# A change to a kernel

A Trainium2 kernel in Tile for eight cores. Each change is traced through the code before it is run; then its result is given, and at the end why.

## The inputs

From the reference program:

~~~python
kernel_name = 'mk_prb_d1_jaxref_r4_476f96'
~~~

The reference program's inputs, by name, type and shape, before any split over the cores:

~~~text
L0_attn_u: bfloat16 [1, 2048, 512]
L0_attn_in_proj_w: bfloat16 [2320, 512]
L0_attn_conv_w: bfloat16 [1280, 4]
L0_attn_conv_b: bfloat16 [1280]
L0_attn_dt_bias: bfloat16 [16]
L0_attn_A_log: bfloat16 [16]
L0_attn_D_skip: bfloat16 [16]
L0_attn_norm_w: bfloat16 [1024]
L0_attn_out_proj_w: bfloat16 [512, 1024]
L0_ffn_w_gate_router: bfloat16 [8, 512]
L0_ffn_w_gate_proj: bfloat16 [8, 192, 512]
L0_ffn_w_up_proj: bfloat16 [8, 192, 512]
L0_ffn_w_down_proj: bfloat16 [8, 512, 192]
~~~

## The kernel

This version passes the check below.

~~~python
import ml_dtypes
import numpy as np
from concourse import bass, mybir
from concourse.libnrt import (
    PhysicalAddress,
    get_dma_mask_from_physical,
    logical_to_physical_core_id,
)
bf16 = mybir.dt.bfloat16
f32 = mybir.dt.float32
u32 = mybir.dt.uint32
ET = mybir.EngineType
AF = mybir.ActivationFunctionType
OP = mybir.AluOpType
GROUPS = [list(range(8))]
PSUM = bass.MemoryType.PSUM
def input_shard_spec():
    return {}
def phys_of(arm, r):
    lg = arm.logical - arm.logical % 8 + r
    return logical_to_physical_core_id(lg, arm.node_id_4, trn_type="TRN2")
def consts():
    i = np.arange(128)
    cb = np.zeros((128, 648), np.float32)
    cb[:, 0:128] = np.eye(128)
    cb[:, 128:256] = 1.0 / 512
    cb[:, 256:384] = i[:, None] <= i[None, :]
    cb[:, 384:512] = 1.0
    cb[:, 512:640] = i[:, None] > i[None, :]
    cb[:, 640:648] = np.arange(8)
    flag = np.ones((8, 128), np.float32)
    flag[0] = 0.0
    return cb.astype(ml_dtypes.bfloat16), flag
def kernel(tc, ins, outs):
    nc = tc.nc
    V, S, G, T, SP = nc.vector, nc.scalar, nc.gpsimd, nc.tensor, nc.sync
    x = ins["L0_attn_u"][0]
    win = ins["L0_attn_in_proj_w"]
    out = outs[0][0]
    cbn, flagn = consts()
    cb_d = nc.inline_tensor(cbn, name="cb_d")
    flag_d = nc.inline_tensor(flagn, name="flag_d")
    with (
        tc.sbuf_pool(name="sb", bufs=1) as sb,
        tc.sbuf_pool(name="wk", bufs=3) as wk,
        tc.tile_pool(name="dram", bufs=1, space=bass.MemoryType.DRAM) as dr,
        tc.tile_pool(name="ps", bufs=4, space=PSUM) as ps,
        tc.tile_pool(name="pst", bufs=2, space=PSUM) as pst,
        tc.tile_pool(name="acc", bufs=2, space=PSUM) as accp,
        tc.manual_schedule(engines={ET.Activation, ET.DVE, ET.Pool, ET.PE, ET.SP}),
    ):
        S.preload_act_table_set("natural_log_exp_and_others")
        pid = SP.partition_id()
        cb = sb.tile([128, 648], bf16, name="cb")
        G.dma_start(out=cb[:], in_=cb_d[:])
        ident, o512, tri, ones, upp = (cb[:, i * 128 : i * 128 + 128] for i in range(5))
        iota8 = cb[:, 640:648]
        xT = sb.tile([128, 4, 272], bf16, name="xT")
        SP.dma_start_transpose(out=xT[:, :, 16:272], in_=x[bass.ds(pid * 256, 256), :])
        apid = S.partition_id()
        hx = sb.tile([12, 128], bf16, name="hx")
        S.dma_start(out=hx[:], in_=x[bass.ds(((apid + 7) % 8) * 256 + 253, 3), :].rearrange("t (k p) -> (t k) p", p=128))
        flag = sb.tile([128, 1], f32, name="flag")
        S.dma_start(out=flag[:], in_=flag_d[bass.ds(apid, 1), :].rearrange("a p -> p a"))
        rows = sb.tile([10, 768], bf16, name="rows")
        G.dma_start(out=rows[:, 0:512], in_=ins["L0_attn_conv_w"].rearrange("(m p) k -> m (p k)", p=128))
        G.dma_start(out=rows[:, 512:640], in_=ins["L0_attn_conv_b"].rearrange("(m p) -> m p", p=128))
        G.dma_start(out=rows[0:8, 640:768], in_=ins["L0_attn_norm_w"].rearrange("(m p) -> m p", p=128))
        bcl = sb.tile([128, 3, 16], bf16, name="bcl")
        for i, n in enumerate(["L0_attn_dt_bias", "L0_attn_A_log", "L0_attn_D_skip"]):
            G.dma_start(out=bcl[:, i, :], in_=ins[n][None, :].to_broadcast([128, 16]))
        wr = sb.tile([8, 512], bf16, name="wr")
        G.dma_start(out=wr[:], in_=ins["L0_ffn_w_gate_router"][:])
        def wT(name, src, r0, r1):
            t = sb.tile([128, 4, r1 - r0], bf16, name=name)
            SP.dma_start_transpose(out=t[:], in_=src[r0:r1, :])
            return t
        W1 = wT("W1", win, 2048, 2320)
        WX = [wT(f"WX{i}", win, 1024 + 512 * i, 1536 + 512 * i) for i in range(2)]
        WZ = wT("WZ", win, 0, 1024)
        xres = sb.tile([128, 2, 512], bf16, name="xres")
        wg_f = ins["L0_ffn_w_gate_proj"].rearrange("e f d -> (e f) d")
        wu_f = ins["L0_ffn_w_up_proj"].rearrange("e f d -> (e f) d")
        WG, WU = [], []
        for i in range(2):
            WG.append(wT(f"WG{i}", wg_f, 768 * i, 768 * i + 768))
            WU.append(wT(f"WU{i}", wu_f, 768 * i, 768 * i + 768))
        wd_f = ins["L0_ffn_w_down_proj"].rearrange("e d f -> (e d) f")
        WDA = sb.tile([128, 8, 512], bf16, name="WDA")
        SP.dma_start_transpose(out=WDA[:].rearrange("p e d -> p (e d)")[:, None, :], in_=wd_f[:, 0:128])
        WDB = sb.tile([128, 8, 512], bf16, name="WDB")
        SP.dma_start_transpose(out=WDB[:].rearrange("p e d -> p (e d)")[:, None, :], in_=wd_f[:, 64:192])
        WO = sb.tile([128, 8, 512], bf16, name="WO")
        SP.dma_start(out=xres[:], in_=x[bass.ds(pid * 256, 256), :].rearrange("(t p) d -> p t d", p=128))
        def pe_warm(n):
            for i in range(n):
                T.matmul(wps[:], lhsT=warm[:, 0:128], rhs=warm[:], start=True, stop=True)
        warm = sb.tile([128, 512], bf16, name="warm")
        V.memset(warm[:], 0.0)
        epsc = sb.tile([128, 1], f32, name="epsc")
        V.memset(epsc[:], 1e-5)
        mhalf = sb.tile([128, 1], f32, name="mhalf")
        V.memset(mhalf[:], -0.5)
        wps = accp.tile([128, 512], f32, tag="acc", name="wps")
        pe_warm(7)
        cwp = pst.tile([128, 40], bf16, tag="t", name="cwp")
        for k in range(4):
            T.transpose(cwp[:, k * 10 : k * 10 + 10], rows[:, k:512:4], ident[0:10, 0:10])
        pe_warm(1)
        cwf = sb.tile([128, 40], f32, name="cwf")
        V.tensor_copy(out=cwf[:], in_=cwp[:])
        dg = sb.tile([128, 10, 4, 128], bf16, name="dg")
        def mkdg(m, eng):
            for k in range(4):
                c = cwf[:, k * 10 + m : k * 10 + m + 1]
                if eng is S:
                    S.activation(out=dg[:, m, k, :], in_=ident, func=AF.Copy, scale=c)
                else:
                    eng.tensor_scalar(out=dg[:, m, k, :], in0=ident, scalar1=c, scalar2=1.0, op0=OP.mult, op1=OP.mult)
        hxp = pst.tile([128, 12], bf16, tag="t", name="hxp")
        T.transpose(hxp[:], hx[:], ident[0:12, 0:12])
        V.tensor_scalar(out=xT[:, :, 13:16], in0=hxp[:].rearrange("p (t k) -> p k t", t=3), scalar1=flag[:, 0:1], scalar2=None, op0=OP.mult)
        pe_warm(1)
        mean_ps = ps.tile([128, 512], f32, tag="mm", name="mean_ps")
        for k in range(4):
            T.matmul(mean_ps[:, 0:259], lhsT=o512, rhs=xT[:, k, 13:272], start=k == 0, stop=k == 3)
        mkdg(7, S)
        for m in (8, 9, 0, 1):
            mkdg(m, G)
        pe_warm(3)
        xc = sb.tile([128, 4, 259], bf16, name="xc")
        sq = sb.tile([128, 4, 259], bf16, name="sq")
        for k in range(4):
            V.tensor_tensor(out=xc[:, k, :], in0=xT[:, k, 13:272], in1=mean_ps[:, 0:259], op=OP.subtract)
            S.activation(out=sq[:, k, :], in_=xc[:, k, :], func=AF.Square)
        var_ps = ps.tile([128, 512], f32, tag="mm", name="var_ps")
        for k in range(4):
            T.matmul(var_ps[:, 0:259], lhsT=o512, rhs=sq[:, k, :], start=k == 0, stop=k == 3)
        vt_ps = pst.tile([128, 512], f32, tag="t", name="vt_ps")
        for tt in range(2):
            for k in range(4):
                T.matmul(vt_ps[:, tt : tt + 1], lhsT=sq[:, k, 3 + tt * 128 : 131 + tt * 128], rhs=o512[:, 0:1], start=k == 0, stop=k == 3)
        dps = pst.tile([128, 512], f32, tag="t", name="dps")
        for tt in range(2):
            for k in range(4):
                T.matmul(dps[:, tt * 16 : tt * 16 + 16], lhsT=xc[:, k, 3 + tt * 128 : 131 + tt * 128], rhs=W1[:, k, 256:272], start=k == 0, stop=k == 3)
        rstd = sb.tile([128, 259], f32, name="rstd")
        rtok = sb.tile([128, 2], f32, name="rtok")
        S.activation(out=rtok[:], in_=vt_ps[:, 0:2], func=AF.Ln, bias=epsc[:, 0:1])
        S.activation(out=rtok[:], in_=rtok[:], func=AF.Exp, scale=-0.5)
        S.activation(out=rstd[:], in_=var_ps[:, 0:259], func=AF.Ln, bias=epsc[:, 0:1])
        S.activation(out=rstd[:], in_=rstd[:], func=AF.Exp, scale=-0.5)
        xn = sb.tile([128, 4, 256], bf16, name="xn")
        for m in (5, 6):
            mkdg(m, V)
        raw = sb.tile([128, 10, 259], bf16, name="raw")
        def inproj(m):
            w, c = (W1, (m - 8) * 128) if m >= 8 else (WX[m // 4], (m % 4) * 128)
            p = accp.tile([128, 512], f32, tag="acc", name="ipp")
            for k in range(4):
                T.matmul(p[:, 0:259], lhsT=w[:, k, c : c + 128], rhs=xc[:, k, :], start=k == 0, stop=k == 3)
            return p
        def evac(m, p):
            V.tensor_tensor(out=raw[:, m, :], in0=p[:, 0:259], in1=rstd[:], op=OP.mult)
        bcf = sb.tile([128, 2, 16], f32, name="bcf")
        V.tensor_copy(out=bcf[:], in_=bcl[:, 0:2, :])
        eA = sb.tile([128, 16], f32, name="eA")
        S.activation(out=eA[:], in_=bcf[:, 1, :], func=AF.Exp)
        dv = sb.tile([128, 8, 32], f32, name="dv")
        u_, a_, dt_, cs_, w2_, w2p, r2, dec_ = (dv[:, i, :] for i in range(8))
        def th(a):
            return a.rearrange("p (t h) -> p t h", t=2)
        for tt in range(2):
            V.scalar_tensor_tensor(out=u_[:, tt * 16 : tt * 16 + 16], in0=dps[:, tt * 16 : tt * 16 + 16], scalar=rtok[:, tt : tt + 1], in1=bcf[:, 0, :], op0=OP.mult, op1=OP.add)
        V.scalar_tensor_tensor(out=a_, in0=u_, scalar=-1.0, in1=u_, op0=OP.mult, op1=OP.max)
        S.activation(out=a_, in_=a_, func=AF.Exp, scale=-1.0)
        S.activation(out=a_, in_=a_, func=AF.Ln, bias=1.0)
        p8 = inproj(8)
        p9 = inproj(9)
        evac(8, p8)
        V.scalar_tensor_tensor(out=dt_, in0=u_, scalar=0.0, in1=a_, op0=OP.max, op1=OP.add)
        dA = sb.tile([128, 32], f32, name="dA")
        V.scalar_tensor_tensor(out=th(dA[:]), in0=th(dt_), scalar=-1.0, in1=eA[:].unsqueeze(1).to_broadcast([128, 2, 16]), op0=OP.mult, op1=OP.mult)
        dAb = sb.tile([128, 32], bf16, name="dAb")
        V.tensor_copy(out=dAb[:], in_=dA[:])
        E = [sb.tile([128, 16, 128], bf16, name=f"E{i}") for i in range(2)]
        def dus(tt, q):
            r = []
            for i in range(4):
                h = tt * 16 + 4 * q + i
                dU = wk.tile([128, 128], bf16, name="dU", bufs=8)
                if i % 2:
                    G.tensor_scalar(out=dU[:], in0=upp, scalar1=dA[:, h : h + 1], scalar2=1.0, op0=OP.mult, op1=OP.mult)
                else:
                    V.tensor_scalar(out=dU[:], in0=upp, scalar1=dA[:, h : h + 1], scalar2=None, op0=OP.mult)
                r.append(dU)
            return r
        def decay(tt, q, r):
            sps = ps.tile([128, 512], f32, tag="mm", name="sps")
            for i in range(4):
                T.matmul(sps[:, i * 128 : i * 128 + 128], lhsT=r[i][:], rhs=tri, start=True, stop=True)
            S.activation(out=E[tt][:, 4 * q : 4 * q + 4, :].rearrange("p h l -> p (h l)"), in_=sps[:], func=AF.Exp)
        mkdg(4, S)
        evac(9, p9)
        p = inproj(0)
        Dt = sb.tile([128, 2, 16], f32, name="Dt")
        eb = sb.tile([128, 32], bf16, name="eb")
        for n in range(8):
            r = dus(n // 4, n % 4)
            pn = inproj(n + 1) if n < 7 else None
            evac(n, p)
            p = pn
            decay(n // 4, n % 4, r)
            if n == 1:
                cps = pst.tile([128, 512], f32, tag="t", name="cps")
                T.matmul(cps[:, 0:32], lhsT=tri, rhs=dAb[:], start=True, stop=True)
                T.matmul(cps[:, 32:64], lhsT=ones, rhs=dAb[:], start=True, stop=True)
                V.tensor_copy(out=cs_, in_=cps[:, 0:32])
                V.tensor_tensor(out=r2, in0=cps[:, 32:64], in1=cs_, op=OP.subtract)
                S.activation(out=eb[:], in_=cps[:, 0:32], func=AF.Exp)
                S.activation(out=Dt[:].rearrange("p t h -> p (t h)"), in_=cps[:, 32:64], func=AF.Exp)
                S.activation(out=dec_, in_=r2, func=AF.Exp)
            if n == 5:
                nbp = pst.tile([128, 18], bf16, tag="t", name="nbp")
                T.transpose(nbp[:, 0:10], rows[:, 512:640], ident[0:10, 0:10])
                T.transpose(nbp[:, 10:18], rows[0:8, 640:768], ident[0:8, 0:8])
                nbf = sb.tile([128, 18], f32, name="nbf")
                V.tensor_copy(out=nbf[:], in_=nbp[:])
                cbf, nwf = nbf[:, 0:10], nbf[:, 10:18]
        for m in (2, 3):
            mkdg(m, G)
        for k in range(4):
            G.tensor_tensor(out=xn[:, k, :], in0=xc[:, k, 3:259], in1=rstd[:, 3:259], op=OP.mult)
        S.preload_act_table_set("silu_and_others")
        def conv(m, o):
            p = ps.tile([128, 512], f32, tag="mm", name="cvp")
            for k in range(4):
                T.matmul(p[:, 0:256], lhsT=dg[:, m, k, :], rhs=raw[:, m, k : k + 256], start=k == 0, stop=k == 3)
            S.activation(out=o, in_=p[:, 0:256], func=AF.Silu, bias=cbf[:, m : m + 1])
        BC = sb.tile([128, 2, 256], bf16, name="BC")
        xsT = sb.tile([128, 8, 256], bf16, name="xsT")
        xs = sb.tile([128, 2, 1024], bf16, name="xs")
        xde = sb.tile([128, 3, 1024], bf16, name="xde")
        zs = sb.tile([128, 8, 256], bf16, name="zs")
        def hb8(ap):
            return ap.unsqueeze(2).to_broadcast([128, 8, 64])
        def h8(ap):
            return ap.rearrange("p (h q) -> p h q", h=8)
        def xtok(half, tt):
            hsl = slice(half * 512, half * 512 + 512)
            tp = pst.tile([128, 512], bf16, tag="t", name="xtp")
            for i in range(4):
                T.transpose(tp[:, i * 128 : i * 128 + 128], xsT[:, half * 4 + i, tt * 128 : tt * 128 + 128], ident)
            w = slice(tt * 16 + half * 8, tt * 16 + half * 8 + 8)
            S.activation(out=xs[:, tt, hsl], in_=tp[:], func=AF.Copy)
            V.tensor_tensor(out=h8(xde[:, tt, hsl]), in0=h8(xs[:, tt, hsl]), in1=hb8(wb[:, w]), op=OP.mult)
        def xdt(tt):
            xv = xs[:, tt, :].rearrange("p (h q) -> p h q", h=16)
            G.tensor_tensor(out=xv, in0=xv, in1=wb[:, 32 + tt * 16 : 48 + tt * 16].unsqueeze(2).to_broadcast([128, 16, 64]), op=OP.mult)
        def zproj(mm):
            p = ps.tile([128, 512], f32, tag="mm", name="zp")
            for j in range(2):
                m = mm * 2 + j
                for k in range(4):
                    T.matmul(p[:, j * 256 : j * 256 + 256], lhsT=WZ[:, k, m * 128 : m * 128 + 128], rhs=xn[:, k, :], start=k == 0, stop=k == 3)
            S.activation(out=zs[:, 2 * mm : 2 * mm + 2, :].rearrange("p m l -> p (m l)"), in_=p[:], func=AF.Silu)
        for m in (8, 9):
            conv(m, BC[:, m - 8, :])
        V.tensor_tensor(out=w2_, in0=dt_, in1=dec_, op=OP.mult)
        V.tensor_tensor(out=w2p[:, 0:16], in0=w2_[:, 0:16], in1=Dt[:, 1, :], op=OP.mult)
        V.tensor_copy(out=w2p[:, 16:32], in_=w2_[:, 16:32])
        wb = sb.tile([128, 80], bf16, name="wb")
        V.tensor_copy(out=wb[:, 0:32], in_=w2p)
        V.tensor_copy(out=wb[:, 32:64], in_=dt_)
        V.tensor_copy(out=wb[:, 64:80], in_=dec_[:, 0:16])
        etp = pst.tile([16, 256], bf16, tag="t", name="etp")
        for tt in range(2):
            T.transpose(etp[:, tt * 128 : tt * 128 + 128], eb[:, tt * 16 : tt * 16 + 16], ident)
        eT = sb.tile([16, 256], bf16, name="eT")
        V.tensor_copy(out=eT[:], in_=etp[:])
        e_d = dr.tile([16, 256], bf16, name="e_d")
        G.dma_start(out=e_d[:], in_=eT[:])
        Ce = sb.tile([128, 16, 256], bf16, name="Ce")
        WrT = sb.tile([128, 4, 9], bf16, name="WrT")
        wrp = pst.tile([128, 4, 8], bf16, tag="t", name="wrp")
        for k in range(4):
            T.transpose(wrp[:, k, :], wr[:, k * 128 : k * 128 + 128], ident[0:8, 0:8])
        V.tensor_copy(out=WrT[:, :, 0:8], in_=wrp[:])
        V.memset(WrT[:, :, 8:9], 1.0 / 512)
        for m in (0, 1):
            conv(m, xsT[:, m, :])
        Btok = sb.tile([128, 2, 128], bf16, name="Btok")
        CBm = sb.tile([128, 2, 128], bf16, name="CBm")
        btp = pst.tile([128, 256], bf16, tag="t", name="btp")
        for tt in range(2):
            T.transpose(btp[:, tt * 128 : tt * 128 + 128], BC[:, 0, tt * 128 : tt * 128 + 128], ident)
        V.tensor_copy(out=Btok[:].rearrange("p t n -> p (t n)"), in_=btp[:])
        cbp = pst.tile([128, 512], f32, tag="t", name="cbp")
        for tt in range(2):
            c = slice(tt * 128, tt * 128 + 128)
            T.matmul(cbp[:, c], lhsT=BC[:, 0, c], rhs=BC[:, 1, c], start=True, stop=True)
        V.tensor_tensor(out=CBm[:], in0=cbp[:, 0:256].rearrange("p (t l) -> p t l", t=2), in1=tri.unsqueeze(1).to_broadcast([128, 2, 128]), op=OP.mult)
        G.tensor_tensor(out=E[1][:], in0=E[1][:], in1=CBm[:, 1:2, :].to_broadcast([128, 16, 128]), op=OP.mult)
        for m in (2, 3):
            conv(m, xsT[:, m, :])
        rps = pst.tile([128, 512], f32, tag="t", name="rps")
        for k in range(4):
            T.matmul(rps[:, 0:8], lhsT=o512, rhs=WrT[:, k, 0:8], start=k == 0, stop=k == 3)
        for tt in range(2):
            c0 = 8 + tt * 9
            for k in range(4):
                T.matmul(rps[:, c0 : c0 + 9], lhsT=xT[:, k, 16 + tt * 128 : 144 + tt * 128], rhs=WrT[:, k, :], start=k == 0, stop=k == 3)
        rs = sb.tile([128, 64], f32, name="rs")
        V.tensor_copy(out=rs[:, 0:26], in_=rps[:, 0:26])
        rr = rs[:, 8:26].rearrange("p (t c) -> p t c", t=2)
        rt = sb.tile([128, 2, 64], f32, name="rt")
        ix = sb.tile([128, 2, 8], u32, name="ix")
        V.tensor_scalar(out=rt[:, :, 40:41], in0=rr[:, :, 8:9], scalar1=-512.0, scalar2=None, op0=OP.mult)
        for tt in range(2):
            V.scalar_tensor_tensor(out=rt[:, tt, 0:8], in0=rs[:, 0:8], scalar=rt[:, tt, 40:41], in1=rr[:, tt, 0:8], op0=OP.mult, op1=OP.add)
        for tt in range(2):
            V.max(out=rt[:, tt, 8:16], in_=rt[:, tt, 0:8])
        for tt in range(2):
            V.max_index(out=ix[:, tt, :], in_max=rt[:, tt, 8:16], in_values=rt[:, tt, 0:8])
        V.tensor_tensor(out=rt[:, :, 42:43], in0=rt[:, :, 9:10], in1=rt[:, :, 8:9], op=OP.subtract)
        V.tensor_tensor(out=rt[:, :, 42:43], in0=rt[:, :, 42:43], in1=rtok[:].unsqueeze(2), op=OP.mult)
        V.tensor_copy(out=rt[:, :, 16:18], in_=ix[:, :, 0:2])
        conv(4, xsT[:, 4, :])
        S.activation(out=rt[:, :, 43:44], in_=rt[:, :, 42:43], func=AF.Tanh, scale=0.5)
        xtok(0, 0)
        conv(5, xsT[:, 5, :])
        xtok(0, 1)
        conv(6, xsT[:, 6, :])
        conv(7, xsT[:, 7, :])
        V.tensor_scalar(out=rt[:, :, 44:45], in0=rt[:, :, 43:44], scalar1=-0.5, scalar2=0.5, op0=OP.mult, op1=OP.add)
        V.tensor_scalar(out=rt[:, :, 45:46], in0=rt[:, :, 43:44], scalar1=0.5, scalar2=0.5, op0=OP.mult, op1=OP.add)
        for q in range(2):
            o = rt[:, :, 24 + 8 * q : 32 + 8 * q]
            V.tensor_tensor(out=o, in0=iota8.unsqueeze(1).to_broadcast([128, 2, 8]), in1=rt[:, :, 16 + q : 17 + q].to_broadcast([128, 2, 8]), op=OP.is_equal)
        for q in range(2):
            o = rt[:, :, 24 + 8 * q : 32 + 8 * q]
            V.tensor_tensor(out=o, in0=o, in1=rt[:, :, 44 + q : 45 + q].to_broadcast([128, 2, 8]), op=OP.mult)
        wbf = sb.tile([128, 2, 8], bf16, name="wbf")
        V.tensor_tensor(out=wbf[:], in0=rt[:, :, 24:32], in1=rt[:, :, 32:40], op=OP.add)
        Dcf = sb.tile([128, 8], f32, name="Dcf")
        for i in range(2):
            V.tensor_copy(out=Dcf[64 * i : 64 * i + 64, :], in_=bcl[64 * i : 64 * i + 64, 2, i:16:2])
        xDz = sb.tile([128, 8, 256], bf16, name="xDz")
        for m in range(8):
            G.tensor_scalar(out=xDz[:, m, :], in0=xsT[:, m, :], scalar1=Dcf[:, m : m + 1], scalar2=1.0, op0=OP.mult, op1=OP.mult)
        zproj(0)
        xtok(1, 0)
        zproj(1)
        xtok(1, 1)
        wtp = accp.tile([8, 256], bf16, tag="acc", name="wtp")
        for tt in range(2):
            T.transpose(wtp[:, tt * 128 : tt * 128 + 128], wbf[:, tt, :], ident)
        wTt = sb.tile([8, 256], bf16, name="wTt")
        w_d = dr.tile([8, 256], bf16, name="w_d")
        wbc = sb.tile([128, 8, 256], bf16, name="wbc")
        send = sb.tile([128, 8, 132], bf16, name="send")
        Dal = sb.tile([128, 8, 2], f32, name="Dal")
        V.tensor_tensor(out=Dal[:], in0=Dt[:, 0, :].rearrange("p (s f) -> p s f", s=8), in1=Dt[:, 1, :].rearrange("p (s f) -> p s f", s=8), op=OP.mult)
        V.tensor_copy(out=send[:, :, 128:130], in_=Dal[:])
        V.tensor_tensor(out=send[:, :, 130:132], in0=Dal[:], in1=send[:, :, 128:130], op=OP.subtract)
        def state(half):
            hsl = slice(half * 512, half * 512 + 512)
            p = ps.tile([128, 512], f32, tag="mm", name="sp_")
            for tt in range(2):
                T.matmul(p[:], lhsT=Btok[:, tt, :], rhs=xde[:, tt, hsl], start=tt == 0, stop=tt == 1)
            S.activation(out=send[:, half * 4 : half * 4 + 4, 0:128], in_=p[:].rearrange("p (s f) -> p s f", s=4), func=AF.Copy)
        xdt(0)
        xdt(1)
        state(0)
        zproj(2)
        state(1)
        rcv = sb.tile([128, 8, 132], bf16, name="rcv")
        with tc.collective(replica_groups=GROUPS, shared_outs=[rcv[:]], sems=1) as cc:
            inc = cc.remote_dma_broadcast_einops(rcv[:], send[:], remote_sem=cc.sems[0], rearrange="R P S F -> S P R F")
            cc.wait_inc(cc.sems[0], inc, acquire=[rcv[:]])
        V.tensor_copy(out=wTt[:], in_=wtp[:])
        G.dma_start(out=Ce[:], in_=e_d[:].unsqueeze(0).to_broadcast([128, 16, 256]))
        G.dma_start(out=w_d[:], in_=wTt[:])
        G.dma_start(out=wbc[:], in_=w_d[:].unsqueeze(0).to_broadcast([128, 8, 256]))
        zproj(3)
        V.tensor_tensor(out=E[0][:], in0=E[0][:], in1=CBm[:, 0:1, :].to_broadcast([128, 16, 128]), op=OP.mult)
        hT = sb.tile([128, 12, 256], bf16, name="hT")
        st0 = sb.tile([128, 1024], f32, name="st0")
        def gu_mm(j):
            i, c = j // 6, (j % 6) * 128
            p = ps.tile([128, 512], f32, tag="mm", name="gup")
            for k in range(4):
                T.matmul(p[:, 0:256], lhsT=WG[i][:, k, c : c + 128], rhs=xn[:, k, :], start=k == 0, stop=k == 3)
            for k in range(4):
                T.matmul(p[:, 256:512], lhsT=WU[i][:, k, c : c + 128], rhs=xn[:, k, :], start=k == 0, stop=k == 3)
            sg = wk.tile([128, 256], bf16, name="sg", bufs=5)
            S.activation(out=sg[:], in_=p[:, 0:256], func=AF.Silu)
            return p, sg
        def gu_up(j, p, sg):
            V.tensor_tensor(out=hT[:, j, :], in0=sg[:], in1=p[:, 256:512], op=OP.mult)
        def gu_w(j):
            e0 = 2 * (j // 3)
            for q in range(2) if j % 3 == 1 else (j % 3 // 2,):
                c = slice(64 * q, 64 * q + 64) if j % 3 == 1 else slice(0, 128)
                V.tensor_tensor(out=hT[c, j, :], in0=hT[c, j, :], in1=wbc[c, e0 + q, :], op=OP.mult)
        def st0mm():
            for half in range(2):
                hsl = slice(half * 512, half * 512 + 512)
                p = accp.tile([128, 512], f32, tag="acc", name="sp0")
                T.matmul(p[:], lhsT=Btok[:, 0, :], rhs=xde[:, 2, hsl], start=True, stop=True)
                S.activation(out=st0[:, hsl], in_=p[:], func=AF.Copy)
        pre = sb.tile([128, 8, 128], f32, name="pre")
        preb = sb.tile([128, 8, 128], bf16, name="preb")
        Df = sb.tile([128, 8, 2], f32, name="Df")
        prv0 = sb.tile([128, 8, 128], bf16, name="prv0")
        V.memset(preb[:, 0, :], 0.0)
        G.tensor_tensor(out=xde[:, 2, :].rearrange("p (h q) -> p h q", h=16), in0=xs[:, 0, :].rearrange("p (h q) -> p h q", h=16),
                        in1=wb[:, 64:80].unsqueeze(2).to_broadcast([128, 16, 64]), op=OP.mult)
        pend = [gu_mm(j) for j in range(3)]
        for j in range(3):
            gu_up(j, *pend[j])
        V.tensor_tensor(out=Df[:], in0=rcv[:, :, 128:130], in1=rcv[:, :, 130:132], op=OP.add)
        V.tensor_copy(out=pre[:, 1, :], in_=rcv[:, 0, 0:128])
        for r in range(2, 8):
            for j in range(2):
                c = slice(j * 64, j * 64 + 64)
                V.scalar_tensor_tensor(out=pre[:, r, c], in0=pre[:, r - 1, c], scalar=Df[:, r - 1, j : j + 1], in1=rcv[:, r - 1, c], op0=OP.mult, op1=OP.add)
        V.tensor_copy(out=preb[:, 1:8, :], in_=pre[:, 1:8, :])
        with tc.collective(replica_groups=GROUPS, shared_outs=[prv0[:]], sems=1) as cc:
            inc = cc.remote_dma_broadcast_einops(prv0[:], preb[:], remote_sem=cc.sems[0], rearrange="R P S F -> S P R F")
            cc.wait_inc(cc.sems[0], inc, acquire=[prv0[:]])
        SP.dma_start_transpose(out=WO[:], in_=ins["L0_attn_out_proj_w"][:])
        for m in range(8):
            G.tensor_tensor(out=xDz[:, m, :], in0=xDz[:, m, :], in1=zs[:, m, :], op=OP.mult)
        G.tensor_tensor(out=Ce[:, :, 128:256], in0=Ce[:, :, 128:256], in1=BC[:, 1:2, 128:256].to_broadcast([128, 16, 128]), op=OP.mult)
        WDM = sb.tile([128, 4, 512], bf16, name="WDM")
        for j in range(3, 12):
            p, sg = gu_mm(j)
            if j == 4:
                st0mm()
            gu_up(j, p, sg)
            if 4 <= j < 8:
                V.tensor_copy(out=WDM[0:64, j - 4, :], in_=WDB[64:128, 2 * (j - 4), :])
                V.tensor_copy(out=WDM[64:128, j - 4, :], in_=WDA[0:64, 2 * (j - 4) + 1, :])
            if j == 5:
                V.tensor_tensor(out=Ce[:, :, 0:128], in0=Ce[:, :, 0:128], in1=BC[:, 1:2, 0:128].to_broadcast([128, 16, 128]), op=OP.mult)
            if j >= 6:
                gu_w(2 * (j - 6))
                gu_w(2 * (j - 6) + 1)
        prv1 = sb.tile([128, 1024], bf16, name="prv1")
        p0 = prv0[:].rearrange("p s f -> p (s f)")
        tmp = pre[:].rearrange("p r f -> p (r f)")
        for m in range(0, 8, 2):
            S.activation(out=WO[:, m, :], in_=WO[:, m, :], func=AF.Copy, scale=nwf[:, m : m + 1])
            V.tensor_scalar(out=WO[:, m + 1, :], in0=WO[:, m + 1, :], scalar1=nwf[:, m + 1 : m + 2], scalar2=None, op0=OP.mult)
        mx = sb.tile([128, 2, 512], f32, name="mx")
        fo = sb.tile([128, 2, 512], bf16, name="fo")
        g = sb.tile([128, 2, 8, 512], bf16, name="g")
        out_v = out.rearrange("(r t p) d -> t p r d", p=128, t=2)
        ybs = [sb.tile([128, 8, 128], bf16, name=f"yb{tt}") for tt in range(2)]
        def down(tt):
            p = accp.tile([128, 512], f32, tag="acc", name="dn")
            for j in range(12):
                i = j // 3
                w = (WDA[:, 2 * i, :], WDM[:, i, :], WDB[:, 2 * i + 1, :])[j % 3]
                T.matmul(p[:], lhsT=hT[:, j, tt * 128 : tt * 128 + 128], rhs=w, start=j == 0, stop=j == 11)
            V.tensor_tensor(out=mx[:, tt, :], in0=p[:], in1=xres[:, tt, :], op=OP.add)
        def yout(tt):
            ts_ = slice(tt * 128, tt * 128 + 128)
            pv = p0 if tt == 0 else prv1[:]
            yb = ybs[tt]
            yq = xde[:, tt, :].rearrange("p (m l) -> p m l", m=8)
            for half in range(2):
                msl = slice(half * 4, half * 4 + 4)
                p = ps.tile([128, 512], f32, tag="mm", name="yp")
                for h in range(half * 8, half * 8 + 8):
                    o = p[64 * (h % 2) : 64 * (h % 2) + 64, (h // 2 % 4) * 128 : (h // 2 % 4) * 128 + 128]
                    T.matmul(o, lhsT=xs[:, tt, h * 64 : h * 64 + 64], rhs=E[tt][:, h, :], start=True, stop=False)
                    T.matmul(o, lhsT=pv[:, h * 64 : h * 64 + 64], rhs=Ce[:, h, ts_], start=False, stop=True)
                V.tensor_tensor(out=yb[:, msl, :], in0=p[:].rearrange("p (m l) -> p m l", m=4), in1=zs[:, msl, ts_], op=OP.mult)
                V.tensor_tensor(out=yb[:, msl, :], in0=yb[:, msl, :], in1=xDz[:, msl, ts_], op=OP.add)
                S.activation(out=yq[:, msl, :], in_=yb[:, msl, :], func=AF.Square)
        def rms(tt):
            yq = xde[:, tt, :].rearrange("p (m l) -> p m l", m=8)
            ss = pst.tile([128, 512], f32, tag="t", name="ss")
            for m in range(8):
                T.matmul(ss[:, 0:1], lhsT=yq[:, m, :], rhs=ones[:, 0:1], start=m == 0, stop=m == 7)
            ssq = wk.tile([128, 2], f32, name="ssq", bufs=2)
            V.tensor_scalar(out=ssq[:, 1:2], in0=ss[:, 0:1], scalar1=1.0 / 1024, scalar2=1e-5, op0=OP.mult, op1=OP.add)
            G.tensor_tensor(out=ssq[:, 0:1], in0=ssq[:, 1:2], in1=mhalf[:], op=OP.pow)
            return ssq
        def final(tt, d0, d1, ssq):
            yb = ybs[tt]
            p = accp.tile([128, 512], f32, tag="acc", name="op")
            for m in range(8):
                T.matmul(p[:, 0 : d1 - d0], lhsT=yb[:, m, :], rhs=WO[:, m, d0:d1], start=m == 0, stop=m == 7)
            V.scalar_tensor_tensor(out=fo[:, tt, d0:d1], in0=p[:, 0 : d1 - d0], scalar=ssq[:, 0:1], in1=mx[:, tt, d0:d1], op0=OP.mult, op1=OP.add)
            with tc.collective(replica_groups=GROUPS, shared_outs=[g[:, tt, :, d0:d1]], sems=1, alternate_barrier_sems=True) as cc:
                for arm in tc.SwitchCoreId([ET.Pool], n=512):
                    me = arm.logical % 8
                    src, dst = phys_of(arm, me), phys_of(arm, 0)
                    pa = PhysicalAddress.from_phys(dst)
                    cc.remote_dma_fused([bass.RemoteDMATransfer(
                        dma_engine_mask=get_dma_mask_from_physical(src, dst), srcs=[fo[:, tt, d0:d1]],
                        dsts=[bass.Dst(g[:, tt, me, d0:d1], rid=pa.rid, pnc=pa.pnc, write_sem=cc.sems[0].sem)])])
                    if me == 0:
                        cc.wait_inc(cc.sems[0], sum(get_dma_mask_from_physical(phys_of(arm, q), dst).bit_count() for q in range(8)), acquire=[g[:, tt, :, d0:d1]])
            with tc.If(pid == 0):
                SP.dma_start(out=out_v[tt][:, :, d0:d1], in_=g[:, tt, :, d0:d1])
        yout(0)
        V.tensor_tensor(out=tmp.rearrange("p (h q) -> p h q", h=16), in0=p0.rearrange("p (h q) -> p h q", h=16),
                        in1=Dt[:, 0, :].unsqueeze(2).to_broadcast([128, 16, 64]), op=OP.mult)
        V.tensor_tensor(out=prv1[:], in0=tmp, in1=st0[:], op=OP.add)
        down(0)
        r0 = rms(0)
        final(0, 0, 512, r0)
        yout(1)
        down(1)
        r1 = rms(1)
        final(1, 0, 256, r1)
        final(1, 256, 512, r1)
~~~

## The check

Each version is built for the chip and then run in the instruction-level simulator with its race detector on. The run must end, and the outputs must be finite and agree with the reference within bounds. A version can fail by a data race, a semaphore race, a deadlock, NaN or inf, wrong values, a read of memory that it has not written, or a refusal by the build. The simulator fills memory that was never written with NaN and refuses most reads of bytes that still belong to an earlier tile. Tile gives a tile its slot at its first write; tiles of one tag take their slots in the order in which the code first writes them, while other ready work may be reordered; a deadlock over slots is found when the kernel is built.

## Change 1, to the kernel above

~~~diff
--- before.py
+++ after.py
@@ -88,10 +88,7 @@
         wd_f = ins["L0_ffn_w_down_proj"].rearrange("e d f -> (e d) f")
         WDA = sb.tile([128, 8, 512], bf16, name="WDA")
         SP.dma_start_transpose(out=WDA[:].rearrange("p e d -> p (e d)")[:, None, :], in_=wd_f[:, 0:128])
-        WDB = sb.tile([128, 8, 512], bf16, name="WDB")
-        SP.dma_start_transpose(out=WDB[:].rearrange("p e d -> p (e d)")[:, None, :], in_=wd_f[:, 64:192])
         WO = sb.tile([128, 8, 512], bf16, name="WO")
-        SP.dma_start(out=xres[:], in_=x[bass.ds(pid * 256, 256), :].rearrange("(t p) d -> p t d", p=128))
         def pe_warm(n):
             for i in range(n):
                 T.matmul(wps[:], lhsT=warm[:, 0:128], rhs=warm[:], start=True, stop=True)
@@ -231,6 +228,19 @@
             mkdg(m, G)
         for k in range(4):
             G.tensor_tensor(out=xn[:, k, :], in0=xc[:, k, 3:259], in1=rstd[:, 3:259], op=OP.mult)
+        WrT = sb.tile([128, 4, 9], bf16, name="WrT")
+        wrp = pst.tile([128, 4, 8], bf16, tag="t", name="wrp")
+        for k in range(4):
+            T.transpose(wrp[:, k, :], wr[:, k * 128 : k * 128 + 128], ident[0:8, 0:8])
+        V.tensor_copy(out=WrT[:, :, 0:8], in_=wrp[:])
+        V.memset(WrT[:, :, 8:9], 1.0 / 512)
+        rps = pst.tile([128, 512], f32, tag="t", name="rps")
+        for k in range(4):
+            T.matmul(rps[:, 0:8], lhsT=o512, rhs=WrT[:, k, 0:8], start=k == 0, stop=k == 3)
+        for tt in range(2):
+            c0 = 8 + tt * 9
+            for k in range(4):
+                T.matmul(rps[:, c0 : c0 + 9], lhsT=xT[:, k, 16 + tt * 128 : 144 + tt * 128], rhs=WrT[:, k, :], start=k == 0, stop=k == 3)
         S.preload_act_table_set("silu_and_others")
         def conv(m, o):
             p = ps.tile([128, 512], f32, tag="mm", name="cvp")
@@ -256,7 +266,7 @@
             V.tensor_tensor(out=h8(xde[:, tt, hsl]), in0=h8(xs[:, tt, hsl]), in1=hb8(wb[:, w]), op=OP.mult)
         def xdt(tt):
             xv = xs[:, tt, :].rearrange("p (h q) -> p h q", h=16)
-            G.tensor_tensor(out=xv, in0=xv, in1=wb[:, 32 + tt * 16 : 48 + tt * 16].unsqueeze(2).to_broadcast([128, 16, 64]), op=OP.mult)
+            V.tensor_tensor(out=xv, in0=xv, in1=wb[:, 32 + tt * 16 : 48 + tt * 16].unsqueeze(2).to_broadcast([128, 16, 64]), op=OP.mult)
         def zproj(mm):
             p = ps.tile([128, 512], f32, tag="mm", name="zp")
             for j in range(2):
@@ -266,6 +276,21 @@
             S.activation(out=zs[:, 2 * mm : 2 * mm + 2, :].rearrange("p m l -> p (m l)"), in_=p[:], func=AF.Silu)
         for m in (8, 9):
             conv(m, BC[:, m - 8, :])
+        rs = sb.tile([128, 64], f32, name="rs")
+        V.tensor_copy(out=rs[:, 0:26], in_=rps[:, 0:26])
+        rr = rs[:, 8:26].rearrange("p (t c) -> p t c", t=2)
+        rt = sb.tile([128, 2, 64], f32, name="rt")
+        ix = sb.tile([128, 2, 8], u32, name="ix")
+        V.tensor_scalar(out=rt[:, :, 40:41], in0=rr[:, :, 8:9], scalar1=-512.0, scalar2=None, op0=OP.mult)
+        for tt in range(2):
+            V.scalar_tensor_tensor(out=rt[:, tt, 0:8], in0=rs[:, 0:8], scalar=rt[:, tt, 40:41], in1=rr[:, tt, 0:8], op0=OP.mult, op1=OP.add)
+        for tt in range(2):
+            V.max(out=rt[:, tt, 8:16], in_=rt[:, tt, 0:8])
+        for tt in range(2):
+            V.max_index(out=ix[:, tt, :], in_max=rt[:, tt, 8:16], in_values=rt[:, tt, 0:8])
+        V.tensor_tensor(out=rt[:, :, 42:43], in0=rt[:, :, 9:10], in1=rt[:, :, 8:9], op=OP.subtract)
+        V.tensor_tensor(out=rt[:, :, 42:43], in0=rt[:, :, 42:43], in1=rtok[:].unsqueeze(2), op=OP.mult)
+        V.tensor_copy(out=rt[:, :, 16:18], in_=ix[:, :, 0:2])
         V.tensor_tensor(out=w2_, in0=dt_, in1=dec_, op=OP.mult)
         V.tensor_tensor(out=w2p[:, 0:16], in0=w2_[:, 0:16], in1=Dt[:, 1, :], op=OP.mult)
         V.tensor_copy(out=w2p[:, 16:32], in_=w2_[:, 16:32])
@@ -281,57 +306,7 @@
         e_d = dr.tile([16, 256], bf16, name="e_d")
         G.dma_start(out=e_d[:], in_=eT[:])
         Ce = sb.tile([128, 16, 256], bf16, name="Ce")
-        WrT = sb.tile([128, 4, 9], bf16, name="WrT")
-        wrp = pst.tile([128, 4, 8], bf16, tag="t", name="wrp")
-        for k in range(4):
-            T.transpose(wrp[:, k, :], wr[:, k * 128 : k * 128 + 128], ident[0:8, 0:8])
-        V.tensor_copy(out=WrT[:, :, 0:8], in_=wrp[:])
-        V.memset(WrT[:, :, 8:9], 1.0 / 512)
-        for m in (0, 1):
-            conv(m, xsT[:, m, :])
-        Btok = sb.tile([128, 2, 128], bf16, name="Btok")
-        CBm = sb.tile([128, 2, 128], bf16, name="CBm")
-        btp = pst.tile([128, 256], bf16, tag="t", name="btp")
-        for tt in range(2):
-            T.transpose(btp[:, tt * 128 : tt * 128 + 128], BC[:, 0, tt * 128 : tt * 128 + 128], ident)
-        V.tensor_copy(out=Btok[:].rearrange("p t n -> p (t n)"), in_=btp[:])
-        cbp = pst.tile([128, 512], f32, tag="t", name="cbp")
-        for tt in range(2):
-            c = slice(tt * 128, tt * 128 + 128)
-            T.matmul(cbp[:, c], lhsT=BC[:, 0, c], rhs=BC[:, 1, c], start=True, stop=True)
-        V.tensor_tensor(out=CBm[:], in0=cbp[:, 0:256].rearrange("p (t l) -> p t l", t=2), in1=tri.unsqueeze(1).to_broadcast([128, 2, 128]), op=OP.mult)
-        G.tensor_tensor(out=E[1][:], in0=E[1][:], in1=CBm[:, 1:2, :].to_broadcast([128, 16, 128]), op=OP.mult)
-        for m in (2, 3):
-            conv(m, xsT[:, m, :])
-        rps = pst.tile([128, 512], f32, tag="t", name="rps")
-        for k in range(4):
-            T.matmul(rps[:, 0:8], lhsT=o512, rhs=WrT[:, k, 0:8], start=k == 0, stop=k == 3)
-        for tt in range(2):
-            c0 = 8 + tt * 9
-            for k in range(4):
-                T.matmul(rps[:, c0 : c0 + 9], lhsT=xT[:, k, 16 + tt * 128 : 144 + tt * 128], rhs=WrT[:, k, :], start=k == 0, stop=k == 3)
-        rs = sb.tile([128, 64], f32, name="rs")
-        V.tensor_copy(out=rs[:, 0:26], in_=rps[:, 0:26])
-        rr = rs[:, 8:26].rearrange("p (t c) -> p t c", t=2)
-        rt = sb.tile([128, 2, 64], f32, name="rt")
-        ix = sb.tile([128, 2, 8], u32, name="ix")
-        V.tensor_scalar(out=rt[:, :, 40:41], in0=rr[:, :, 8:9], scalar1=-512.0, scalar2=None, op0=OP.mult)
-        for tt in range(2):
-            V.scalar_tensor_tensor(out=rt[:, tt, 0:8], in0=rs[:, 0:8], scalar=rt[:, tt, 40:41], in1=rr[:, tt, 0:8], op0=OP.mult, op1=OP.add)
-        for tt in range(2):
-            V.max(out=rt[:, tt, 8:16], in_=rt[:, tt, 0:8])
-        for tt in range(2):
-            V.max_index(out=ix[:, tt, :], in_max=rt[:, tt, 8:16], in_values=rt[:, tt, 0:8])
-        V.tensor_tensor(out=rt[:, :, 42:43], in0=rt[:, :, 9:10], in1=rt[:, :, 8:9], op=OP.subtract)
-        V.tensor_tensor(out=rt[:, :, 42:43], in0=rt[:, :, 42:43], in1=rtok[:].unsqueeze(2), op=OP.mult)
-        V.tensor_copy(out=rt[:, :, 16:18], in_=ix[:, :, 0:2])
-        conv(4, xsT[:, 4, :])
         S.activation(out=rt[:, :, 43:44], in_=rt[:, :, 42:43], func=AF.Tanh, scale=0.5)
-        xtok(0, 0)
-        conv(5, xsT[:, 5, :])
-        xtok(0, 1)
-        conv(6, xsT[:, 6, :])
-        conv(7, xsT[:, 7, :])
         V.tensor_scalar(out=rt[:, :, 44:45], in0=rt[:, :, 43:44], scalar1=-0.5, scalar2=0.5, op0=OP.mult, op1=OP.add)
         V.tensor_scalar(out=rt[:, :, 45:46], in0=rt[:, :, 43:44], scalar1=0.5, scalar2=0.5, op0=OP.mult, op1=OP.add)
         for q in range(2):
@@ -342,6 +317,41 @@
             V.tensor_tensor(out=o, in0=o, in1=rt[:, :, 44 + q : 45 + q].to_broadcast([128, 2, 8]), op=OP.mult)
         wbf = sb.tile([128, 2, 8], bf16, name="wbf")
         V.tensor_tensor(out=wbf[:], in0=rt[:, :, 24:32], in1=rt[:, :, 32:40], op=OP.add)
+        wtp = accp.tile([8, 256], bf16, tag="acc", name="wtp")
+        for tt in range(2):
+            T.transpose(wtp[:, tt * 128 : tt * 128 + 128], wbf[:, tt, :], ident)
+        wTt = sb.tile([8, 256], bf16, name="wTt")
+        V.tensor_copy(out=wTt[:], in_=wtp[:])
+        w_d = dr.tile([8, 256], bf16, name="w_d")
+        G.dma_start(out=w_d[:], in_=wTt[:])
+        wbc = sb.tile([128, 8, 256], bf16, name="wbc")
+        SP.dma_start(out=wbc[:], in_=w_d[:].unsqueeze(0).to_broadcast([128, 8, 256]))
+        WDB = sb.tile([128, 8, 512], bf16, name="WDB")
+        SP.dma_start_transpose(out=WDB[:].rearrange("p e d -> p (e d)")[:, None, :], in_=wd_f[:, 64:192])
+        SP.dma_start_transpose(out=WO[:], in_=ins["L0_attn_out_proj_w"][:])
+        SP.dma_start(out=xres[:], in_=x[bass.ds(pid * 256, 256), :].rearrange("(t p) d -> p t d", p=128))
+        for m in (0, 1):
+            conv(m, xsT[:, m, :])
+        Btok = sb.tile([128, 2, 128], bf16, name="Btok")
+        CBm = sb.tile([128, 2, 128], bf16, name="CBm")
+        btp = pst.tile([128, 256], bf16, tag="t", name="btp")
+        for tt in range(2):
+            T.transpose(btp[:, tt * 128 : tt * 128 + 128], BC[:, 0, tt * 128 : tt * 128 + 128], ident)
+        V.tensor_copy(out=Btok[:].rearrange("p t n -> p (t n)"), in_=btp[:])
+        cbp = pst.tile([128, 512], f32, tag="t", name="cbp")
+        for tt in range(2):
+            c = slice(tt * 128, tt * 128 + 128)
+            T.matmul(cbp[:, c], lhsT=BC[:, 0, c], rhs=BC[:, 1, c], start=True, stop=True)
+        V.tensor_tensor(out=CBm[:], in0=cbp[:, 0:256].rearrange("p (t l) -> p t l", t=2), in1=tri.unsqueeze(1).to_broadcast([128, 2, 128]), op=OP.mult)
+        G.tensor_tensor(out=E[1][:], in0=E[1][:], in1=CBm[:, 1:2, :].to_broadcast([128, 16, 128]), op=OP.mult)
+        for m in (2, 3):
+            conv(m, xsT[:, m, :])
+        conv(4, xsT[:, 4, :])
+        xtok(0, 0)
+        conv(5, xsT[:, 5, :])
+        xtok(0, 1)
+        conv(6, xsT[:, 6, :])
+        conv(7, xsT[:, 7, :])
         Dcf = sb.tile([128, 8], f32, name="Dcf")
         for i in range(2):
             V.tensor_copy(out=Dcf[64 * i : 64 * i + 64, :], in_=bcl[64 * i : 64 * i + 64, 2, i:16:2])
@@ -352,12 +362,6 @@
         xtok(1, 0)
         zproj(1)
         xtok(1, 1)
-        wtp = accp.tile([8, 256], bf16, tag="acc", name="wtp")
-        for tt in range(2):
-            T.transpose(wtp[:, tt * 128 : tt * 128 + 128], wbf[:, tt, :], ident)
-        wTt = sb.tile([8, 256], bf16, name="wTt")
-        w_d = dr.tile([8, 256], bf16, name="w_d")
-        wbc = sb.tile([128, 8, 256], bf16, name="wbc")
         send = sb.tile([128, 8, 132], bf16, name="send")
         Dal = sb.tile([128, 8, 2], f32, name="Dal")
         V.tensor_tensor(out=Dal[:], in0=Dt[:, 0, :].rearrange("p (s f) -> p s f", s=8), in1=Dt[:, 1, :].rearrange("p (s f) -> p s f", s=8), op=OP.mult)
@@ -369,20 +373,18 @@
             for tt in range(2):
                 T.matmul(p[:], lhsT=Btok[:, tt, :], rhs=xde[:, tt, hsl], start=tt == 0, stop=tt == 1)
             S.activation(out=send[:, half * 4 : half * 4 + 4, 0:128], in_=p[:].rearrange("p (s f) -> p s f", s=4), func=AF.Copy)
-        xdt(0)
-        xdt(1)
         state(0)
         zproj(2)
         state(1)
+        zproj(3)
+        for m in range(8):
+            G.tensor_tensor(out=xDz[:, m, :], in0=xDz[:, m, :], in1=zs[:, m, :], op=OP.mult)
         rcv = sb.tile([128, 8, 132], bf16, name="rcv")
         with tc.collective(replica_groups=GROUPS, shared_outs=[rcv[:]], sems=1) as cc:
             inc = cc.remote_dma_broadcast_einops(rcv[:], send[:], remote_sem=cc.sems[0], rearrange="R P S F -> S P R F")
             cc.wait_inc(cc.sems[0], inc, acquire=[rcv[:]])
-        V.tensor_copy(out=wTt[:], in_=wtp[:])
-        G.dma_start(out=Ce[:], in_=e_d[:].unsqueeze(0).to_broadcast([128, 16, 256]))
-        G.dma_start(out=w_d[:], in_=wTt[:])
-        G.dma_start(out=wbc[:], in_=w_d[:].unsqueeze(0).to_broadcast([128, 8, 256]))
-        zproj(3)
+        for tt in range(2):
+            G.dma_start(out=Ce[:, :, tt * 128 : tt * 128 + 128], in_=e_d[:, tt * 128 : tt * 128 + 128].unsqueeze(0).to_broadcast([128, 16, 128]))
         V.tensor_tensor(out=E[0][:], in0=E[0][:], in1=CBm[:, 0:1, :].to_broadcast([128, 16, 128]), op=OP.mult)
         hT = sb.tile([128, 12, 256], bf16, name="hT")
         st0 = sb.tile([128, 1024], f32, name="st0")
@@ -414,39 +416,35 @@
         Df = sb.tile([128, 8, 2], f32, name="Df")
         prv0 = sb.tile([128, 8, 128], bf16, name="prv0")
         V.memset(preb[:, 0, :], 0.0)
-        G.tensor_tensor(out=xde[:, 2, :].rearrange("p (h q) -> p h q", h=16), in0=xs[:, 0, :].rearrange("p (h q) -> p h q", h=16),
-                        in1=wb[:, 64:80].unsqueeze(2).to_broadcast([128, 16, 64]), op=OP.mult)
-        pend = [gu_mm(j) for j in range(3)]
-        for j in range(3):
-            gu_up(j, *pend[j])
-        V.tensor_tensor(out=Df[:], in0=rcv[:, :, 128:130], in1=rcv[:, :, 130:132], op=OP.add)
-        V.tensor_copy(out=pre[:, 1, :], in_=rcv[:, 0, 0:128])
-        for r in range(2, 8):
-            for j in range(2):
-                c = slice(j * 64, j * 64 + 64)
-                V.scalar_tensor_tensor(out=pre[:, r, c], in0=pre[:, r - 1, c], scalar=Df[:, r - 1, j : j + 1], in1=rcv[:, r - 1, c], op0=OP.mult, op1=OP.add)
-        V.tensor_copy(out=preb[:, 1:8, :], in_=pre[:, 1:8, :])
-        with tc.collective(replica_groups=GROUPS, shared_outs=[prv0[:]], sems=1) as cc:
-            inc = cc.remote_dma_broadcast_einops(prv0[:], preb[:], remote_sem=cc.sems[0], rearrange="R P S F -> S P R F")
-            cc.wait_inc(cc.sems[0], inc, acquire=[prv0[:]])
-        SP.dma_start_transpose(out=WO[:], in_=ins["L0_attn_out_proj_w"][:])
-        for m in range(8):
-            G.tensor_tensor(out=xDz[:, m, :], in0=xDz[:, m, :], in1=zs[:, m, :], op=OP.mult)
-        G.tensor_tensor(out=Ce[:, :, 128:256], in0=Ce[:, :, 128:256], in1=BC[:, 1:2, 128:256].to_broadcast([128, 16, 128]), op=OP.mult)
         WDM = sb.tile([128, 4, 512], bf16, name="WDM")
-        for j in range(3, 12):
+        for j in range(12):
             p, sg = gu_mm(j)
-            if j == 4:
+            if j == 7:
                 st0mm()
+            if j == 7:
+                V.tensor_tensor(out=Df[:], in0=rcv[:, :, 128:130], in1=rcv[:, :, 130:132], op=OP.add)
+                V.tensor_copy(out=pre[:, 1, :], in_=rcv[:, 0, 0:128])
+                for r in range(2, 8):
+                    for j in range(2):
+                        c = slice(j * 64, j * 64 + 64)
+                        V.scalar_tensor_tensor(out=pre[:, r, c], in0=pre[:, r - 1, c], scalar=Df[:, r - 1, j : j + 1], in1=rcv[:, r - 1, c], op0=OP.mult, op1=OP.add)
+                V.tensor_copy(out=preb[:, 1:8, :], in_=pre[:, 1:8, :])
+                with tc.collective(replica_groups=GROUPS, shared_outs=[prv0[:]], sems=1) as cc:
+                    inc = cc.remote_dma_broadcast_einops(prv0[:], preb[:], remote_sem=cc.sems[0], rearrange="R P S F -> S P R F")
+                    cc.wait_inc(cc.sems[0], inc, acquire=[prv0[:]])
+                G.tensor_tensor(out=Ce[:, :, 128:256], in0=Ce[:, :, 128:256], in1=BC[:, 1:2, 128:256].to_broadcast([128, 16, 128]), op=OP.mult)
             gu_up(j, p, sg)
-            if 4 <= j < 8:
-                V.tensor_copy(out=WDM[0:64, j - 4, :], in_=WDB[64:128, 2 * (j - 4), :])
-                V.tensor_copy(out=WDM[64:128, j - 4, :], in_=WDA[0:64, 2 * (j - 4) + 1, :])
-            if j == 5:
+            gu_w(j)
+            if j < 2:
+                xdt(j)
+            if j == 2:
+                V.tensor_tensor(out=xde[:, 2, :].rearrange("p (h q) -> p h q", h=16), in0=xs[:, 0, :].rearrange("p (h q) -> p h q", h=16),
+                                in1=wb[:, 64:80].unsqueeze(2).to_broadcast([128, 16, 64]), op=OP.mult)
+            if 3 <= j < 7:
+                V.tensor_copy(out=WDM[0:64, j - 3, :], in_=WDB[64:128, 2 * (j - 3), :])
+                V.tensor_copy(out=WDM[64:128, j - 3, :], in_=WDA[0:64, 2 * (j - 3) + 1, :])
+            if j == 8:
                 V.tensor_tensor(out=Ce[:, :, 0:128], in0=Ce[:, :, 0:128], in1=BC[:, 1:2, 0:128].to_broadcast([128, 16, 128]), op=OP.mult)
-            if j >= 6:
-                gu_w(2 * (j - 6))
-                gu_w(2 * (j - 6) + 1)
         prv1 = sb.tile([128, 1024], bf16, name="prv1")
         p0 = prv0[:].rearrange("p s f -> p (s f)")
         tmp = pre[:].rearrange("p r f -> p (r f)")
@@ -507,15 +505,15 @@
                         cc.wait_inc(cc.sems[0], sum(get_dma_mask_from_physical(phys_of(arm, q), dst).bit_count() for q in range(8)), acquire=[g[:, tt, :, d0:d1]])
             with tc.If(pid == 0):
                 SP.dma_start(out=out_v[tt][:, :, d0:d1], in_=g[:, tt, :, d0:d1])
+        down(0)
         yout(0)
         V.tensor_tensor(out=tmp.rearrange("p (h q) -> p h q", h=16), in0=p0.rearrange("p (h q) -> p h q", h=16),
                         in1=Dt[:, 0, :].unsqueeze(2).to_broadcast([128, 16, 64]), op=OP.mult)
         V.tensor_tensor(out=prv1[:], in0=tmp, in1=st0[:], op=OP.add)
-        down(0)
         r0 = rms(0)
         final(0, 0, 512, r0)
+        down(1)
         yout(1)
-        down(1)
         r1 = rms(1)
         final(1, 0, 256, r1)
         final(1, 256, 512, r1)
~~~

### Trace

1. Hunks in order.
 - WDB's transpose and the xres load leave the head of the SP queue.
 - WrT, wrp and rps (tag "t") move to after the xn products.
 - `xdt` goes from G to V.
 - rs, rt and ix move after conv 8 and 9.
 - The old Wr/conv/router block is removed; Tanh, wbf, wtp (tag "acc"), wTt, w_d and wbc come earlier, with wbc on SP. WDB, WO and xres are loaded after wbc on SP, and the conv/xtok block follows.
 - The xdt calls leave the place before `state(0)`; zproj(3) and the xDz products move before the first collective; Ce is loaded in two halves on G.
 - The pend loop and the loop over 3..11 become one `for j in range(12)`, which now contains the prefix scan and the second collective.
 - down is placed before yout.

2. Tag "t" (2 slots). First writes run cps, nbp, wrp, rps, etp, btp, cbp, xtp. Does an early rps block anything? wrp takes the slot of cps, whose V and S readers come at n == 1. rps takes that of nbp, read by the `nbf` copy at n == 5. etp takes wrp's slot after `V.tensor_copy(out=WrT[:, :, 0:8], in_=wrp[:])`, which precedes it on V. btp takes rps's slot after `V.tensor_copy(out=rs[:, 0:26], in_=rps[:, 0:26])`, which needs only matmuls issued earlier on PE. No cycle appears.

3. Operands of the moved router. rps reads WrT columns 0 to 8; `V.memset(WrT[:, :, 8:9], 1.0 / 512)` stands before it, and xT and o512 are early. `rtok` is written before the decay loop. The Tanh still follows the silu preload and the column-42 product. All bytes have writers.

4. wtp in "acc" (2 slots): the earlier users are `wps` and the ipp tiles, the last evacuated at n = 7. Does SP read w_d before it lands? They are Tile tiles, so the DRAM dependency yields a wait. The G write of w_d needs only V work behind the wbf sum, so the wait on SP ends. WDB, WO and xres follow on SP and have no consumer before the gate/up loop.

5. The transposes WDB and WO are both on SP, one stream, and WO now precedes the collective rather than following it. The Trainium skill's DMA page warns against crossbar transposes beside remote writes; Tile serializes transposes against collective computes and remote sends. No unordered access is printed here.

6. Pool order: the E[1] product, the xDz scalings, the xDz×zs products, then the collective. zs rows 0 to 7 come from zproj(0) to zproj(3), all traced before the xDz×zs loop. Ce's two halves cover columns 0:128 and 128:256, and both products with BC come after (at j == 7 and j == 8). Pool no longer has to run xdt; xdt on V uses bf16 SBUF operands with start partition 0, which is legal.

7. xs and xde[:, 2]. xde rows 0 and 1 are formed in xtok from unscaled xs. In the loop xdt(0) runs at j = 0 and xdt(1) at j = 1, then at j = 2 `xde[:, 2, :]` is formed from xs[:, 0] times dec, the same meaning as before. st0mm at j = 7 reads it afterwards. This part is in order.

8. Running the merged loop. Trip j = 0: gu_mm(0), `gu_up(0)` writes hT[:, 0, :], gu_w(0) scales it by wbc row 0, xdt(0). Trip j = 4: hT[:, 4, :], gu_w(4) with e0 = 2 and q = 0, 1, and WDM[:, 1]. WDM is complete over j = 3..6.

9. Trip j = 7: `p, sg = gu_mm(j)` computes chunk 7. st0mm runs. Then under the second `if j == 7:` the scan is `for r in range(2, 8):` / `for j in range(2):`. Is the inner name the same as the outer one? Yes: both are in the same function body, `kernel`, and a Python for loop opens no scope. After the scan j is 1.

10. Following that value: `gu_up(j, p, sg)` is now gu_up(1, ...), so the product of chunk 7 lands in hT[:, 1, :], over the finished chunk 1. `gu_w(j)` scales hT[:, 1, :] with expert rows 0 and 1. `if j < 2:` is true, so `xdt(1)` runs a second time and xs[:, 1, :] is multiplied by dt twice. In the earlier version the scan stood outside any j loop, so the same inner name did no harm.

11. Does a later trip write hT[:, 7, :]? The outer iterator is unaffected and yields 8, 9, 10 and 11, writing hT rows 8 to 11. The gu_w calls touch only their own j. Row 7 of hT is therefore written nowhere: `hT = sb.tile([128, 12, 256], ...)` has no memset.

12. Its reader: `down(0)` runs `for j in range(12)` with `lhsT=hT[:, j, tt * 128 : tt * 128 + 128]`; at j = 7 it reads 128 columns never written, and down(1) reads the other 128. The tile sits in a bufs=1 pool under its own name, so the bytes are fresh and filled with NaN. The read occurs on every schedule.

13. Ring of sg and ps: gu_mm(j) takes one ps slot of 4 and one sg of 5 per trip, and gu_up reads both even with the wrong j. No slot cycle results. The second collective's inputs preb[:, 0] (memset) and preb[:, 1:8] are written before it; prv0 has readers only after its wait.

14. Tail: down before yout uses "acc", one dn tile at a time, read by mx on V; op follows. yout reads prv0, xs, Ce and E; prv1 is formed before yout(1). Order holds.

15. Weighing: the doubled dt scaling and the overwritten chunk 1 would give wrong values, but those show only in the comparison at the end. The certain earlier event is the matmul in `down(0)` reading hT row 7, memory that no instruction writes. NaN in the accumulator would be its consequence only if the read were let through. The forecast is a failure by a read of never-written memory, with a report as NaN the nearest alternative.

Verdict before the run: it reads memory that it has not written, or goes out of bounds (chance of passing: 2 in 100).

### Result

The version read memory that it had not written, or went out of bounds.

~~~text
concourse.bass_interp.WorkerFailure: Worker process crashed during simulation: 1 (exit code 1), 2 (exit code 1), 3 (exit code 1), 4 (exit code 1), 5 (exit code 1), 6 (exit code 1), 7 (exit code 1), 8 (exit code 1)
Worker 1 raised RuntimeError: Attempt to read data for sbuf tensor hT_739 (id: 100) accessed memory that's uninitialized
(The other workers' errors are in this exception's `raised`, and on stderr.)
~~~

## Trying a fix

Steps 9 to 12 of the trace found this fault. The message's `hT_739` is the tile `hT`: the scan's `for j in range(2):` leaves `j` at 1 in the trip of chunk 7, so row 7 is never written and `down(0)` reads it. Renaming the scan's index restores `gu_up`, `gu_w` and the `xdt` test together.

~~~diff
--- before.py
+++ after.py
@@ -426,7 +426,7 @@
                 V.tensor_copy(out=pre[:, 1, :], in_=rcv[:, 0, 0:128])
                 for r in range(2, 8):
-                    for j in range(2):
-                        c = slice(j * 64, j * 64 + 64)
-                        V.scalar_tensor_tensor(out=pre[:, r, c], in0=pre[:, r - 1, c], scalar=Df[:, r - 1, j : j + 1], in1=rcv[:, r - 1, c], op0=OP.mult, op1=OP.add)
+                    for f in range(2):
+                        c = slice(f * 64, f * 64 + 64)
+                        V.scalar_tensor_tensor(out=pre[:, r, c], in0=pre[:, r - 1, c], scalar=Df[:, r - 1, f : f + 1], in1=rcv[:, r - 1, c], op0=OP.mult, op1=OP.add)
                 V.tensor_copy(out=preb[:, 1:8, :], in_=pre[:, 1:8, :])
                 with tc.collective(replica_groups=GROUPS, shared_outs=[prv0[:]], sems=1) as cc:
~~~

With `f` as the scan's index, `j` stays 7, so `gu_up` and `gu_w` fill all twelve rows of `hT` and `xdt(1)` runs once. The name `f` is used nowhere else in `kernel`, and no tile or slot changes. The remaining risk is a second fault hidden behind the crash, in the moved transposes or in the collective placed inside the loop. None is visible in the order of the printed lines, so a pass is likely. Chance of passing: 88 in 100.

The patched version passed the check.

The pass confirms that `hT` row 7 is now written and that the moved transposes, slots and collective hold in the check; the patched version was not run on a chip. The patch cures the fault: it renames a Python index and alters nothing else. It adds no order and gives up no part of the change. No other place needs mending, since no other printed loop inside a chunk trip rebinds `j`.

## Why change 1 failed

A Python `for` loop opens no scope, so a nested loop over an outer loop's name changes what the rest of that trip sees, while the outer iterator goes on unharmed. That is Python's scoping, seen in the code; the crash comes from the checker's refusal of unwritten reads. Before the change the scan stood outside the chunk loops, so its own `j` did no harm.

A chip would be harmed too (not run): the same instructions would multiply stale SBUF bytes, overwrite chunk 1 and scale `xs[:, 1, :]` twice.

The trace in hindsight. Steps 9 to 12 decided it and hold. The result settles that the read comes first, ahead of any value comparison.

One sentence of step 4 is too narrow: the G write of `w_d` does not need "only V work", since `wTt` also depends on the Tanh on S and on the PE transposes into `wtp`. All of these are issued before it, so the step's conclusion that the wait on SP ends still holds.

The repeated `xdt(1)` and the overwritten chunk 1 are absent from the patched version.

To carry over. When a block with its own loop is moved inside another Python loop, check whether the inner variable reuses the outer name. If it does, follow every later use of that name in the trip; the reuse does harm only where such a use expects the outer value. Check also that each row the reader loops over is still written.
